# A change to a kernel

A Trainium2 kernel in raw Bass. Each change is traced through the code before it is run; then its result is given, and at the end why.

## The inputs

From the reference program:

~~~python
kernel_name = 'mk_macaron_d2_jaxref_r8_0cad33'
~~~

The reference program's inputs, by name, type and shape:

~~~text
L0_attn_x: float32 [4, 256, 512]
L0_attn_wq: float32 [512, 512]
L0_attn_wk: float32 [512, 128]
L0_attn_wv: float32 [512, 128]
L0_attn_wo: float32 [512, 512]
L0_ffn_gate_w: float32 [8, 512]
L0_ffn_base_w: float32 [512, 512]
L0_ffn_base_b: float32 [512]
L0_ffn_lora_A: float32 [8, 16, 512]
L0_ffn_lora_B: float32 [8, 512, 16]
L1_attn_in_proj_w: float32 [18560, 512]
L1_attn_conv_w: float32 [10240, 1, 4]
L1_attn_conv_b: float32 [10240]
L1_attn_dt_bias: float32 [128]
L1_attn_D: float32 [128]
L1_attn_norm_w: float32 [8192]
L1_attn_out_proj_w: float32 [512, 8192]
L1_ffn_W_gate: float32 [1376, 512]
L1_ffn_W_up: float32 [1376, 512]
L1_ffn_W_down: float32 [512, 1376]
~~~

## The kernel

This version passes the check below. Parts that the changes do not touch are left out, as marked.

~~~python
from contextlib import ExitStack
import numpy as np
import concourse.bass as bass
from concourse import mybir
ALU = mybir.AluOpType
ACT = mybir.ActivationFunctionType
F32 = mybir.dt.float32
F32R = mybir.dt.float32r
BF16 = mybir.dt.bfloat16
AX = mybir.AxisListType
P = 128
B, S, D = 4, 256, 512
KC = D // P
NT = B * S // P
# ... lines 15 to 17 left out
HALF0 = W0 // 2
NH, NKV, HD = 32, 8, 16
NQKV = (NH + 2 * NKV) * HD
F = 1376
NF = -(-F // P)
MH, MP, NG, NST = 128, 64, 8, 128
# ... lines 24 to 31 left out
PX, PBC = 7, 5
CP_BC = NG * TPG * PX
CP_DT = CP_BC + NG * 2 * PBC
CP_END = CP_DT + 1
def build(nc, x_in, w0_in, b0_in, lb_in, wqkv_in, wo_in, fa_in, fb_in, ma_in, mb_in, dtw_in, chp_in, cst_in, out):
    ctx = ExitStack()
    top = [-(-nc.sbuf_base // 64) * 64]
    def place(name, shape, dt, at=None):
        size = int(np.prod(shape[1:])) * (2 if dt == BF16 else 4)
        where = top[0] if at is None else at
        t = nc.alloc_sbuf_tensor_at(name, shape, dt, offset=where)
        if at is None:
            top[0] += -(-size // 32) * 32
        assert where + size <= nc.sbuf_usable_end, name
        return t
    x = place("x", [P, NT, D], F32)
    xTh = place("xTh", [P, KC, NT * P], F32R)
    xTl = place("xTl", [P, KC, NT * P], F32R)
# ... lines 50 to 56 left out
    slotA_at = top[0]
    wAh = place("wAh", [P, SLOTA, 512], F32R)
    wAl = place("wAl", [P, SLOTA, 512], F32R)
    slotB_at = top[0]
    wBh = place("wBh", [P, SLOTB, 512], F32R)
    wBl = place("wBl", [P, SLOTB, 512], F32R)
    rawA = place("rawA", [P, SLOTA, 512], F32, slotA_at + SLOTA * 512 * 4)
    rawB = place("rawB", [P, SLOTB, 512], F32, slotB_at + SLOTB * 512 * 4)
    region = top[0]
    wqh = place("wqh", [P, KC, NQKV], F32R, slotA_at)
# ... lines 67 to 72 stand in the diff
    negb = place("negb", [P, 4, P], BF16)
    w0h = place("w0h", [P, KC, W0], F32R)
    w0l = place("w0l", [P, KC, W0], F32R)
    lbh = place("lbh", [P, D], F32R)
    lbl = place("lbl", [P, D], F32R)
# ... lines 78 to 87 left out
    vv = place("vv", [P, NT, NKV, 3 * HD], F32)
    kT_at = top[0]
    kT = place("kT", [P, 2, NT * P], F32)
    kBD = [place("kBD0", [P, 2, 2, 4, 2 * P], F32R), place("kBD1", [P, 2, 2, 4, 2 * P], F32R, slotA_at)]
    w0raw = place("w0raw", [P, KC, W0], F32, kT_at)
    PS_SLOTS, RS = 5, 8
    pr_at = top[0]
    pr_a = place("pr_a", [P, 3, 2, 4, P], F32)
    pr_b = place("pr_b", [P, 2, 2, 4, P], F32, slotA_at + 16384)
    def probs(n):
# ... lines 98 to 103 stand in the diff
    def unit_heads(n, h):
        return range(4) if n % 16 < 8 else range(2 * h, 2 * h + 2)
    def second_halves(n):
        return 8 * (n // 16) + max(0, n % 16 - 7)
    LAG = 4
    wq_at = top[0]
    PT = place("PT", [P, 2, 4, 4, P], F32)
    wqraw = place("wqraw", [P, KC, NQKV], F32, wq_at)
    QK = (NH + NKV) * 2 * HD
    qk = place("qk", [P, 2, NH + NKV, 2 * HD], F32, pr_at)
# ... lines 114 to 121 stand in the diff
    top[0] = region
    gs = place("gs", [P, 2, 512], F32)
    hs = place("hs", [P, 2, 512], F32)
    hh = place("hh", [P, 2, 512], F32R)
    hl = place("hl", [P, 2, 512], F32R)
    top[0] = region
    dtt = place("dtt", [P, NT, MH], F32)
    ctok = place("ctok", [P, NT, MH], F32)
    wdt = place("wdt", [P, B, MH], F32)
    oacc_at = top[0]
    oacc = place("oacc", [P, NT, D], F32)
    csf = place("csf", [P, NT, P], F32, oacc_at)
    erow = place("erow", [P, B, P], F32, oacc_at + 4096)
# ... lines 135 to 139 left out
    cbO = place("cbO", [P, B, P], F32)
    xdt_at = top[0]
    xdt = place("xdt", [P, NT, P], F32)
    dA = place("dA", [P, NT, MH], F32, xdt_at)
    xo = place("xo", [P, B, P], F32)
    eb_at = top[0]
    eb = place("eb", [P, 2, 2, NT + B, P], F32)
    yT_at = top[0]
# ... lines 148 to 157 left out
    ps = ctx.enter_context(nc.psum_tensor("ps", [P, 8, 512], F32))
    scr = nc.dram_tensor("scr_decays", (MH, NT + B, P), F32, kind="Internal").ap()
# ... lines 160 to 168 left out
    w0_s = [sem(f"w0_loaded{kc}") for kc in range(KC)]
    lb_s, wq_s, wo_s, b0_s = (sem(n) for n in ("lb_loaded", "wqkv_loaded", "wo_loaded", "b0_loaded"))
    wres_hi, wres_lo = sem("resident_hi"), sem("resident_lo")
# ... lines 172 to 174 left out
    x_new = sem("x_tile_updated")
    ln_var, ln_rstd, ln_norm, ln_tp, ln_hi, ln_lo = (
        sem(n) for n in ("ln_variance", "ln_rstd", "ln_normalized", "ln_transposed", "ln_hi", "ln_lo"))
    dve_step = sem("dve_step")
    act_step = sem("act_step")
    l0_bias, l0_mm, l0_max, l0_exp, l0_lw = (sem(n) for n in ("l0_bias", "l0_products", "l0_max", "l0_exp", "l0_lw"))
    l0_lwt, l0_lwhi, l0_lwlo, l0_lora = (sem(n) for n in ("l0_lw_transposed", "l0_lw_hi", "l0_lw_lo", "l0_lora"))
    a_proj, a_v, a_rope, a_qkt, a_qt, a_kt = (
# ... lines 183 to 185 left out
    a_s, a_nm, a_exp, a_rc, a_p, a_tr, a_pt, a_pv, a_ohi, a_olo, a_o = (
        sem(n) for n in ("a_scores", "a_negmax", "a_exp", "a_recip", "a_probs", "a_probs_transposed", "a_probsT_ready",
# ... lines 188 to 217 left out
    XB = [0, 0, 8, 16, 24, 24 + NT * NG]
    A0M = 2 * 2 * NF
    A0G = A0M + 1
    NA_G = 2 + 2 * TPG
# ... lines 222 to 231 left out
    TBANK = YBANK
# ... lines 233 to 235 left out
    AHEAD = 4
    def ln_tile(k, t):
        return (k, t) if t < NT else (k + 1, t - NT)
# ... lines 239 to 280 left out
    def _(sp):
# ... lines 282 to 284 left out
        for kc in range(KC):
            sp.dma_start(w0raw[:, kc, :], w0_in[:, kc, :]).then_inc(w0_s[kc], 16)
# ... lines 287 to 293 left out
        def load_A(n, src, g=0, per=0):
# ... lines 295 to 303 left out
            sp.dma_start(rawA[:, slot, :], src).then_inc(rawA_s[slot], 16)
        def load_B(n, src, g=0, per=0):
# ... lines 306 to 312 left out
            sp.dma_start(rawB[:, slot, :], src).then_inc(rawB_s[slot], 16)
        def swiglu_loads(a0, b0, first):
            if first:
                sp.wait_ge(a_o, NT)
# ... lines 317 to 326 left out
        def mamba_A(i, g):
            src = ma_in[g * NA_G + i] if isinstance(g, int) else ma_in[bass.ds(g * NA_G + i, 1)].squeeze(0)
            load_A(A0G + i, src, g, NA_G)
        def mamba_B(i, g):
            src = mb_in[g * TPG + i] if isinstance(g, int) else mb_in[bass.ds(g * TPG + i, 1)].squeeze(0)
# ... lines 332 to 338 left out
        def step(v, g, last=False):
# ... lines 340 to 372 left out
        sp.dma_start(scr[:, NT:NT + B, :], erow[:, :, :]).then_inc(m_scr, 16)
# ... lines 374 to 382 left out
        for t in range(NT):
            sp.wait_ge(x_new, XB[5] + NT + t + 1)
# ... lines 385 to 387 left out
    def _(pool):
# ... lines 389 to 394 left out
        def split_lo(k, lo, raw, hi):
            pool.wait_ge(wres_hi, k + 1)
            nc.gpsimd.tensor_tensor(lo, raw, hi.bitcast(F32), ALU.subtract).then_inc(wres_lo, 1)
# ... lines 398 to 400 left out
        pool.wait_ge(w0_lo, KC)
# ... lines 402 to 405 left out
        def bias(i, k):
            for t in range(NT + AHEAD - 3):
                layer_rstd(*ln_tile(k, t + 3))
                if t < NT:
                    pool.wait_ge(ln_norm, 8 * k + t + 1)
                    pool.wait_ge(l0_lw, 8 * i + t + 1)
                    nc.gpsimd.tensor_tensor(x[:, t, :], x[:, t, :], bh[:, :], ALU.add).then_inc(l0_bias, 1)
# ... lines 413 to 436 left out
        for t in range(NT):
            if t == NT - 1:
                pool.wait_ge(a_proj, NT)
# ... lines 440 to 443 left out
            nc.gpsimd.tensor_tensor(qk[:, t % 2, 0:NH, HD:2 * HD].bitcast(F32R), qs[:, t % 2, :, :],
                                    qk[:, t % 2, 0:NH, 0:HD], ALU.subtract).then_inc(a_ql, 1)
# ... lines 446 to 499 left out
        def square(v, g, p):
            pool.wait_ge(m_yg, 2 * (g * TPG + v) + p + 1 + FREE)
            half = slice(512 * p, 512 * p + 512)
            y = gt[:, v % 2, half]
            if v == 0:
                pool.wait_ge(m_ss, g + FREE)
                nc.gpsimd.tensor_tensor(sq[:, half], y, y, ALU.mult).then_inc(m_sq, 1)
            else:
# ... lines 508 to 511 left out
                nc.gpsimd.tensor_tensor(sq[:, half], sq[:, half], sqt[:, :], ALU.add).then_inc(m_sq, 1)
# ... lines 513 to 516 left out
        def step(v, g, last=False, first=False):
# ... lines 518 to 529 left out
        def last_rstd(p):
            pool.wait_ge(m_var, NG + p + FREE)
            tiles = slice(4 * p, 4 * p + 4)
            nc.gpsimd.tensor_tensor(rstd[:, tiles], ss[:, tiles], cst[:, C_POW:C_POW + 4],
                                    ALU.pow).then_inc(m_rstd, 1)
        def finish():
            last_rstd(0)
            for t in range(AHEAD):
# ... lines 538 to 556 left out
    def _(act):
        def layer_hi(k, t, bank):
            act.wait_ge(ln_tp, 8 * k + t + 1)
            nc.scalar.activation(xTh[:, :, t * P:(t + 1) * P], ps[:, bank, :].rearrange("p (k t) -> p k t", k=KC),
                                 ACT.Copy).then_inc(ln_hi, 1)
        def normalise(k, t):
            a, n = t % 2, 8 * k + t
            act.wait_ge(ln_shift, SHIFTS[k] + t + 1)
            if n >= 2:
                act.wait_ge(ln_tp, n - 1)
            nc.scalar.activation(work[:, a, :], x[:, t, :], ACT.Identity, bias=bsh[:, a:a + 1],
                                 scale=brs[:, a:a + 1]).then_inc(ln_norm, 1)
        def w0_split(kc):
            act.wait_ge(w0_s[kc], 16)
            nc.scalar.activation(w0h[:, kc, :], w0raw[:, kc, :], ACT.Copy).then_inc(w0_hi, 1)
        def attention_constants():
            nc.scalar.activation(identb[:, :], ident, ACT.Copy).then_inc(act_step, 1)
            for j in range(4):
                nc.scalar.activation(negb[:, j, :], cst[:, C_NEG:C_NEG + P], ACT.Copy).then_inc(act_step, 1)
        w0_split(0)
        normalise(0, 0)
        w0_split(1)
        layer_hi(0, 0, 1)
        w0_split(2)
        w0_split(3)
        normalise(0, 1)
        act.wait_ge(lb_s, 16)
        nc.scalar.activation(lbh[:, :], lb_raw[:, :], ACT.Copy).then_inc(wres_hi, 1)
        def hi_A(n, g=0, per=0):
            act.wait_ge(rawA_s[n % SLOTA], g * (16 * per // SLOTA) + after_slot_fill(n, SLOTA))
            nc.scalar.activation(wAh[:, n % SLOTA, :], rawA[:, n % SLOTA, :], ACT.Copy).then_inc(A_hi, 1)
        def hi_B(n, g=0, per=0):
# ... lines 589 to 600 stand in the diff
                    n = 8 * i + t - 1
                    act.wait_ge(l0_lwt, n + 1)
                    if n >= 2:
                        act.wait_ge(l0_lora, n - 1)
                    nc.scalar.activation(lwTh[:, n % 2, :], ps[:, 0, 0:P], ACT.Copy).then_inc(l0_lwhi, 1)
                if 0 <= t < NT:
                    act.wait_ge(l0_max, 8 * i + t + 1)
                    nc.scalar.activation(e2[:, t % 2, :], v8[:, t % 2, 0:1], ACT.Exp, bias=v8[:, t % 2, 1:2],
# ... lines 609 to 611 left out
                if i == 0 and t == 2:
                    act.wait_ge(wq_s, 16)
                    nc.scalar.activation(wqh[:, :, :], wqraw[:, :, :], ACT.Copy).then_inc(wres_hi, 1)
                if i == 0 and t == 4:
                    act.wait_ge(wo_s, 16)
                    nc.scalar.activation(woh[:, :, :], worh[:, :, :], ACT.Copy).then_inc(wres_hi, 1)
# ... lines 618 to 622 left out
        def key_hi(b, j):
            rows = slice(32 * j, 32 * j + 32)
            act.wait_ge(a_kt, 2 * b + 2)
            act.wait_ge(pads, 2 + min(b, 1))
            if b >= 2:
                act.wait_ge(a_s, UNITS * (b - 1))
            nc.scalar.activation(kBD[b % 2][rows, 0, :, j, :], kT[rows, :, b * S:(b + 1) * S],
# ... lines 630 to 635 left out
                                     ACT.Copy).then_inc(a_qt, 1)
        for t in range(NT):
            if AHEAD <= t + 1 < NT:
                layer_hi(1, t + 1, 0)
# ... lines 640 to 646 stand in the diff
            act.wait_ge(a_rope, t + 1)
            if t >= 2:
                act.wait_ge(a_qkt, t - 1)
            nc.scalar.activation(qk[:, t % 2, 0:NH, 0:HD].bitcast(F32R), qs[:, t % 2, :, :],
# ... lines 651 to 653 left out
        def exps(n, h):
            m = unit(n, h)
            heads = unit_heads(n, h)
            wide = S if n % 16 >= 8 else P
            act.wait_ge(a_nm, m + 1)
# ... lines 659 to 665 stand in the diff
        for n in range(N + LAG + 2):
            n3 = n - LAG
            if 0 <= n3 < 16 * B and n3 % 16 >= 8:
                act.wait_ge(a_tr2, second_halves(n3))
                if n3 % 4 == 0:
# ... lines 671 to 682 stand in the diff
                b, s = n // 16, n % 16
                if n == 2:
                    act.wait_ge(a_qkt, NT - 1)
                elif n == 3:
# ... lines 687 to 695 left out
                if b + 1 < B and 3 <= s < 7:
                    key_hi(b + 1, s - 3)
        experts(1, 2)
        def swiglu(i, k, a0, b0):
            steps = ln_steps(i, k)
            for s in range(2 * NF):
# ... lines 702 to 711 left out
                if s in steps:
                    layer_hi(*steps[s], 2 - 2 * (n % 2))
# ... lines 714 to 728 left out
        def fetch_starts(to, g, n):
            heads = slice(2 * TPG * g, 2 * TPG * g + n) if isinstance(g, int) else bass.ds(g * (2 * TPG), n)
            nc.scalar.activation(to[:, :, :], ctok[:, :, heads], ACT.Copy).then_inc(m_par, 1)
        def param(slot, tile, which):
            at = TPG * PX + tile * PBC + which if tile < 2 else (tile - 2) // 2 * PX + which
            return gpar[:, slot, at:at + 1]
        def conv_start(g, c, slot):
# ... lines 736 to 739 left out
            elif n == 5:
# ... lines 741 to 744 left out
        def conv_silu(g, c):
            tile, half = c // 2, slice(512 * (c % 2), 512 * (c % 2) + 512)
            act.wait_ge(m_tap, 3 * conv_index(g, c) + 3)
            if tile < 2:
                dst = (bT, cT)[tile][:, half]
                if not (isinstance(g, int) and g == 0):
                    act.wait_ge(m_cb, g * B)
# ... lines 752 to 777 left out
        def decay_exp(v, g, p):
            act.wait_ge(m_neg, 2 * (g * TPG + v) + p + 1)
            e = eb[:, v % 2, :, 4 * p:4 * p + 4, :].rearrange("p h t q -> p h (t q)")
            nc.scalar.activation(e, e, ACT.Exp, scale=-1.0).then_inc(m_exp, 1)
        def y_hi(g, v, p):
# ... lines 783 to 785 left out
            half = slice(512 * p, 512 * p + 512)
            nc.scalar.activation(yTh[:, v % 2, half], gt[:, v % 2, half], ACT.Copy,
                                 scale=param(0, 2 + 2 * v, 6)).then_inc(m_yhi, 1)
        def step(v, g, last=False, first=False):
# ... lines 790 to 865 left out
        def dt_act(p, i):
# ... lines 867 to 875 left out
            elif i == 2:
                nc.scalar.activation(dts[:, 2, cols], dts[:, 1, cols], ACT.Exp, scale=-1.0).then_inc(m_dts, 1)
# ... lines 878 to 896 left out
        def end_decays():
            act.wait_ge(m_ends, 2)
            nc.scalar.activation(wdt[:, :, :], wdt[:, :, :], ACT.Exp).then_inc(m_u, 1)
# ... lines 900 to 954 left out
        nc.scalar.activation(erow[:, :, :], csf[:, 1:NT:2, :], ACT.Exp).then_inc(m_erow, 1)
# ... lines 956 to 969 left out
    def _(dve):
# ... lines 971 to 975 left out
        def layer_stats(k, t):
            s = t % 2
            if k == 0:
                dve.wait_ge(x_in_s[t], 16)
            else:
                dve.wait_ge(x_new, XB[k] + t + 1)
            link(nc.vector.bn_stats(bst[:, s, :], x[:, t, :]))
            link(nc.vector.bn_aggr(bmv[:, s, :], bst[:, s, :]))
            nc.vector.tensor_scalar(brs[:, s:s + 1], bmv[:, s, 1:2], EPS, None, ALU.add).then_inc(ln_var, 1)
        def layer_norm(k, t):
# ... lines 986 to 989 left out
            nc.vector.tensor_scalar(work[:, s, :], x[:, t, :], bmv[:, s, 0:1], brs[:, s:s + 1],
                                    ALU.subtract, ALU.mult).then_inc(ln_norm, 1)
        def shift(k, t):
            a, n = t % 2, 8 * k + t
            dve.wait_ge(ln_rstd, n + 1)
            if n >= 2:
                dve.wait_ge(ln_norm, n - 1)
            nc.vector.tensor_scalar(bsh[:, a:a + 1], bmv[:, a, 0:1], brs[:, a:a + 1], -1.0, ALU.mult,
                                    ALU.mult).then_inc(ln_shift, 1)
        def layer_lo(k, t, bank):
            dve.wait_ge(ln_hi, 8 * k + t + 1)
            cols = slice(t * P, (t + 1) * P)
            nc.vector.tensor_tensor(xTl[:, :, cols], ps[:, bank, :].rearrange("p (k t) -> p k t", k=KC),
                                    xTh[:, :, cols].bitcast(F32), ALU.subtract).then_inc(ln_lo, 1)
        def layer(k, first, end, bank, update=None):
            for t in range(first, end + 2):
                if update and t < NT:
                    update(t)
                if t < NT:
                    layer_stats(k, t)
                if first <= t - 1 < NT:
# ... lines 1011 to 1027 stand in the diff
                layer_lo(0, 0, 1)
                w0_rest(2)
# ... lines 1030 to 1046 stand in the diff
                    m = t - 2
                    dve.wait_ge(l0_lora, 8 * i + m + 1)
                    dve.wait_ge(l0_bias, 8 * i + m + 1)
                    nc.vector.scalar_tensor_tensor(out=x[:, m, 0:HALF0], in0=ps[:, 2 + m % 3, 0:HALF0], scalar=0.5,
                                                   in1=x[:, m, 0:HALF0], op0=ALU.mult, op1=ALU.add)
                    nc.vector.scalar_tensor_tensor(out=x[:, m, HALF0:D], in0=ps[:, 5 + m % 3, 0:D - HALF0], scalar=0.5,
                                                   in1=x[:, m, HALF0:D], op0=ALU.mult,
                                                   op1=ALU.add).then_inc(x_new, 1)
# ... lines 1055 to 1059 left out
                if 0 <= t < NT:
                    s, bank = t % 2, 5 + t % 3
                    logits = ps[:, bank, W0 - E - HALF0:W0 - HALF0]
                    dve.wait_ge(l0_mm, 8 * i + t + 1)
# ... lines 1064 to 1070 left out
                    nc.vector.tensor_scalar(dn[:, s, 0:1], e2[:, s, :], 1.0, 0.5, ALU.add, ALU.mult)
# ... lines 1072 to 1074 left out
                    link(nc.vector.tensor_tensor(oh[:, s, 2, :], oh[:, s, 0, :], oh[:, s, 1, :], ALU.add))
                    if 8 * i + t >= 2:
                        dve.wait_ge(l0_lwt, 8 * i + t - 1)
                    nc.vector.scalar_tensor_tensor(
                        out=lw[:, s, :].rearrange("p (e r) -> p e r", e=E),
                        in0=ps[:, bank, D - HALF0:D - HALF0 + E * R].rearrange("p (e r) -> p e r", e=E),
# ... lines 1081 to 1084 left out
        def rope(t):
            dve.wait_ge(a_proj, t + 1)
            if t >= 1:
                dve.wait_ge(a_rope, t)
            if t >= 2:
                dve.wait_ge(a_qkt, t - 1)
                dve.wait_ge(a_ql, t - 1)
            c = t % 2
            cos, sin = (cst[:, at + HD * c:at + HD * (c + 1)] for at in (C_COS, C_SIN))
# ... lines 1094 to 1100 stand in the diff
                    last = nc.vector.tensor_tensor(
                        rs[:, h0:h0 + nh, 8 * o:8 * o + 8], src[:, :, 8 - 8 * o:16 - 8 * o],
                        sin[:, 8 * o:8 * o + 8].unsqueeze(1).to_broadcast([P, nh, 8]), ALU.mult)
            link(last)
            nc.vector.tensor_tensor(qs[:, t % 2, 0:24, :], qs[:, t % 2, 0:24, :], rs[:, 0:24, :], ALU.add)
            nc.vector.tensor_tensor(qs[:, t % 2, 24:32, :], rk[:, 0:8, :], rs[:, 24:32, :], ALU.add)
            nc.vector.tensor_tensor(qk[:, t % 2, NH:NH + NKV, :].rearrange("p h (w d) -> p h w d", w=2),
                                    rk[:, 8:16, :].unsqueeze(2).to_broadcast([P, NKV, 2, HD]),
                                    rs[:, 32:40, :].unsqueeze(2).to_broadcast([P, NKV, 2, HD]),
                                    ALU.add).then_inc(a_rope, 1)
        def attention():
            dve.wait_ge(wres_lo, 9)
            dve.wait_ge(ln_norm, 8 + AHEAD)
            layer_stats(1, AHEAD)
            layer_norm(1, AHEAD)
            layer_stats(1, AHEAD + 1)
            def keys(t):
                dve.wait_ge(a_qkt, t + 1)
                nc.vector.tensor_scalar(kT[:, :, t * P:(t + 1) * P], ps[:, 1, 0:256].rearrange("p (a t) -> p a t", a=2),
                                        HD ** -0.5, None, ALU.mult).then_inc(a_kt, 1)
            def negated_max(n, h):
# ... lines 1122 to 1128 stand in the diff
                    layer_lo(1, t + 1, 0)
                if AHEAD + 2 <= t + 3 < NT:
                    layer_stats(1, t + 3)
                if AHEAD + 1 <= t + 2 < NT:
                    layer_norm(1, t + 2)
# ... lines 1134 to 1136 left out
            N = 16 * B
            for n in range(N + LAG + 4):
                if n < N:
                    negated_max(n, 0)
                if 0 <= n - LAG < N:
                    n3 = n - LAG
# ... lines 1143 to 1147 left out
                if n < N and n % 16 >= 8:
                    negated_max(n, 1)
                if 0 <= n - 1 < N:
                    n1 = n - 1
                    dve.wait_ge(a_exp, unit(n1, 1 if n1 % 16 >= 8 else 0) + 1)
                    if n1 >= RS:
                        dve.wait_ge(a_p, n1 - RS + 1)
                    nc.vector.reciprocal(rc[:, n1 % RS, :], sm[:, n1 % RS, :]).then_inc(a_rc, 1)
                if n == 3:
                    keys(NT - 1)
# ... lines 1158 to 1170 stand in the diff
            steps = ln_steps(i, k)
            if i == 0:
                dve.wait_ge(ln_norm, 8 * k + AHEAD)
                layer_stats(k, AHEAD)
                layer_norm(k, AHEAD)
                layer_stats(k, AHEAD + 1)
            for s in range(2 * NF):
                n = 2 * NF * i + s
                if i == 1 and s == 1:
                    for t in range(AHEAD + 2, NT):
# ... lines 1181 to 1187 left out
                if s in steps:
                    layer_lo(*steps[s], 2 - 2 * (n % 2))
# ... lines 1190 to 1192 left out
                if s in steps:
# ... lines 1194 to 1196 left out
                    if t % 4 < 2:
                        layer_stats(kn, t + 2)
                if s == NF and i == 0:
                    layer_stats(k + 1, 0)
                    layer_norm(k + 1, 0)
                    layer_stats(k + 1, 1)
                if s % NF == NF - 1 and (i, s) != (0, 2 * NF - 1):
                    dve.wait_ge(m_out, DN[i] + s + 1)
                    for q in range(4):
                        t = 4 * (s // NF) + q
                        nc.vector.scalar_tensor_tensor(out=x[:, t, :], in0=ps[:, 4 + q, :], scalar=0.5, in1=x[:, t, :],
                                                       op0=ALU.mult, op1=ALU.add).then_inc(x_new, 1)
        def param(g, tile, which):
            if tile < 2:
                at = CP_BC + tile * PBC + which
                per = 2 * PBC
            else:
                at = (tile - 2) // 2 * PX + which
                per = TPG * PX
            if isinstance(g, int):
                at = at + g * per
                return chp[:, at:at + 1]
            return chp[:, bass.ds(g * per + at, 1)]
        def taps(g, c, which=(1, 2, 3)):
            n = conv_index(g, c)
            acc = conv_acc(g, c).rearrange("p (b l) -> p b l", b=2)
            src = ps[:, chunk_bank(g, c), :].rearrange("p (b l) -> p b l", b=2)
            for j in which:
# ... lines 1225 to 1228 left out
                nc.vector.scalar_tensor_tensor(out=acc[:, :, j:S], in0=src[:, :, 0:S - j],
                                               scalar=param(g, c // 2, 3 - j), in1=acc[:, :, j:S],
                                               op0=ALU.mult, op1=ALU.add).then_inc(m_tap, 1)
        def mask_cb(g, b):
            bank = CBANK[b % 2]
            dve.wait_ge(m_cb, B * g + b + 1)
# ... lines 1235 to 1237 left out
        def scale_x(v, g, p):
            k = g * TPG + v
            dve.wait_ge(m_tr, 2 * k + p + 1)
            h = slice(2 * k, 2 * k + 2) if isinstance(g, int) else bass.ds(2 * k, 2)
            src = ps[:, TBANK[p], :].rearrange("p (t h d) -> p t h d", t=4, h=2)
# ... lines 1243 to 1247 left out
        def decay_off(v, g, p):
# ... lines 1249 to 1257 left out
            if v == 0:
                dve.wait_ge(m_cbm, B * (g + 1))
# ... lines 1260 to 1267 left out
        def skip(g, v, p):
            k = 2 * (g * TPG + v) + p
            half = slice(512 * p, 512 * p + 512)
            dve.wait_ge(m_y, k + 1 + FREE)
            nc.vector.scalar_tensor_tensor(out=xc[:, v % 2, half], in0=xc[:, v % 2, half],
                                           scalar=param(g, 2 + 2 * v, 5), in1=ps[:, YBANK[p], :], op0=ALU.mult,
                                           op1=ALU.add).then_inc(m_yx, 1)
        def gate(g, v, p):
            k = 2 * (g * TPG + v) + p
            half = slice(512 * p, 512 * p + 512)
# ... lines 1278 to 1281 left out
        def y_lo(g, v, p):
            half = slice(512 * p, 512 * p + 512)
# ... lines 1284 to 1287 left out
        def update(g, t):
# ... lines 1289 to 1291 left out
            nc.vector.scalar_tensor_tensor(out=x[:, t, :], in0=oacc[:, t, :], scalar=rstd[:, t:t + 1],
                                           in1=x[:, t, :], op0=ALU.mult, op1=ALU.add).then_inc(x_new, 1)
        def evacuate(v, g, t):
# ... lines 1295 to 1297 left out
            if j == 0:
                if not (isinstance(g, int) and g == 0):
                    update(g - 1, t)
                    dve.wait_ge(x_new, g * NT + XB[4] + t + 1)
                nc.vector.tensor_copy(oacc[:, t, :], ps[:, OBANK[t % 3], :]).then_inc(m_osum, 1)
            else:
                dve.wait_ge(m_osum, 32 * g + done - 8 + FREE)
                nc.vector.tensor_tensor(oacc[:, t, :], ps[:, OBANK[t % 3], :], oacc[:, t, :],
                                        ALU.add).then_inc(m_osum, 1)
        def mean_square(g, bank):
            dve.wait_ge(m_ss, g + 1 + FREE)
            nc.vector.tensor_scalar(ss[:, :], ps[:, bank, 0:NT], 1.0 / GROUP, EPS, ALU.mult,
                                    ALU.add).then_inc(m_var, 1)
        def last_mean_square(p):
            dve.wait_ge(m_ss, NG + p + FREE)
            nc.vector.tensor_scalar(ss[:, 4 * p:4 * p + 4], ps[:, SBANK[p], 0:4], 1.0 / GROUP, EPS, ALU.mult,
                                    ALU.add).then_inc(m_var, 1)
        def last_evacuate(t):
# ... lines 1316 to 1318 left out
            nc.vector.tensor_tensor(oacc[:, t, :], ps[:, FBANK[t], :], oacc[:, t, :], ALU.add).then_inc(m_osum, 1)
        def finish():
# ... lines 1321 to 1328 left out
            for t in range(AHEAD):
# ... lines 1330 to 1333 left out
                if t >= 2:
                    dve.wait_ge(ln_norm, 8 * 5 + t - 1)
# ... lines 1336 to 1346 left out
            dve.wait_ge(ln_norm, 8 * 5 + AHEAD)
# ... lines 1348 to 1353 left out
        def step(v, g, last=False, first=False):
# ... lines 1355 to 1408 left out
        def add_down(t):
            nc.vector.scalar_tensor_tensor(out=x[:, t, :], in0=ps[:, t, :], scalar=0.5, in1=x[:, t, :],
                                           op0=ALU.mult, op1=ALU.add).then_inc(x_new, 1)
# ... lines 1412 to 1446 left out
        layer_lo(4, 7, 5)
# ... lines 1448 to 1456 left out
        for b in range(B):
# ... lines 1458 to 1484 left out
    def _(pe):
        def mm(o, l, r, start, end, **kw):
            return nc.tensor.matmul(o, l, r, start=start, stop=end, **kw)
        def product(o, lh, ll, rh, rl, start=True, end=True, **kw):
            passes = [(a, b) for l, r in ((lh, rh), (lh, rl), (ll, rh)) for a, b in zip(l, r)]
            for n, (a, b) in enumerate(passes):
                last = mm(o, a, b, start and n == 0, end and n == len(passes) - 1, **kw)
            return last
        def layer_transpose(k, t, bank, single):
            pe.wait_ge(ln_norm, 8 * k + t + 1)
            need = 8 * k + t + (0 if single else -1)
            if need >= 1:
                pe.wait_ge(ln_lo, need)
            for kc in range(KC):
                last = nc.tensor.transpose(ps[:, bank, kc * P:(kc + 1) * P], work[:, t % 2, kc * P:(kc + 1) * P], ident)
            last.then_inc(ln_tp, 1)
        def xT(t):
            cols = slice(t * P, (t + 1) * P)
            return [xTh[:, kc, cols] for kc in range(KC)], [xTl[:, kc, cols] for kc in range(KC)]
        def experts(i, k):
            def lora(m):
                n = 8 * i + m
                pe.wait_ge(l0_lwlo, n + 1)
                if n == 0:
                    pe.wait_ge(wres_lo, 1)
                for q, (a, w) in enumerate(((lwTh, lbh), (lwTh, lbl), (lwTl, lbh))):
                    mm(ps[:, 2 + m % 3, 0:HALF0], a[:, n % 2, :], w[:, 0:HALF0], False, q == 2, skip_group_check=True)
                    last = mm(ps[:, 5 + m % 3, 0:D - HALF0], a[:, n % 2, :], w[:, HALF0:D], False, q == 2,
                              skip_group_check=True)
                last.then_inc(l0_lora, 1)
            def weighted(m):
                n = 8 * i + m
                pe.wait_ge(l0_lw, n + 1)
# ... lines 1518 to 1524 stand in the diff
                if 0 <= t < NT:
                    if early:
                        pe.wait_ge(ln_hi, 1)
                    else:
                        pe.wait_ge(ln_lo, 8 * k + t + 1)
                    if t >= 3:
                        pe.wait_ge(x_new, XB[k] + 8 * (k > 0) + t - 2)
                    xh, xl = xT(t)
                    passes = [(a, w, kc) for a, w in ((xh, w0h), (xh, w0l), (xl, w0h)) for kc in range(KC)]
                    for n, (a, w, kc) in enumerate(passes):
                        if early and n < KC:
                            pe.wait_ge(w0_hi, kc + 1)
                        elif early and n < 2 * KC:
                            pe.wait_ge(w0_lo, kc + 1)
                        elif early and n == 2 * KC:
                            pe.wait_ge(ln_lo, 1)
                        if early and n == 2 * KC:
                            layer_transpose(k, 1, 1, True)
# ... lines 1543 to 1545 left out
                            weighted(t - 1)
                        for half in range(2):
                            last = mm(ps[:, (2, 5)[half] + t % 3, 0:HALF0], a[kc],
                                      w[:, kc, half * HALF0:(half + 1) * HALF0], n == 0, n == len(passes) - 1)
                    last.then_inc(l0_mm, 1)
# ... lines 1551 to 1558 stand in the diff
            pe.wait_ge(wres_lo, 9)
            pe.wait_ge(act_step, 5)
            pe.wait_ge(x_new, XB[1] + NT)
            def head_transposes(t):
                pe.wait_ge(a_rope, t + 1)
# ... lines 1564 to 1567 left out
                for m in range(10):
                    bank, at = ((6 + m // 4), m % 4) if m < 8 else (1, m - 8)
                    last = nc.tensor.transpose(ps[:, bank, at * P:(at + 1) * P],
# ... lines 1571 to 1573 left out
            def scores(n, h):
                b, s = n // 16, n % 16
                qc, tt, r = s // 8, s // 4 % 2, s % 4
                m = unit(n, h)
                if m >= 4:
# ... lines 1579 to 1585 stand in the diff
                    last = mm(to, q, kBD[b % 2][:, 1, tt, :, 0:P], False, True)
# ... lines 1587 to 1594 stand in the diff
                    last = nc.tensor.transpose(ps[:, 6 + kc, j * P:(j + 1) * P], probs(n)[:, kc, j, :], ident)
                last.then_inc((a_tr, a_tr2)[kc], 1)
# ... lines 1597 to 1612 stand in the diff
            for n in range(N + LAG + 3):
                if n < N:
                    b, s = n // 16, n % 16
                    if s == 0:
# ... lines 1617 to 1621 left out
                    elif n == 2:
# ... lines 1623 to 1627 left out
                if n == LAG:
                    pe.wait_ge(a_qt, 2 * NT)
                    pe.wait_ge(a_kt, NT)
                if n >= LAG + 1 and (n - LAG - 1) % 4 == 3 and n - LAG - 1 < N:
                    u = (n - LAG - 1) // 4
# ... lines 1633 to 1636 left out
                    if u >= 1:
                        pe.wait_ge(a_olo, u)
                    terms = [(kc, par) for kc in range(qc + 1) for par in range(2)]
                    for q, (kc, par) in enumerate(terms):
                        for j in range(4):
                            cols = slice(HD, 3 * HD) if par == 0 else slice(0, 2 * HD)
                            last = mm(ps[32 * j:32 * j + 32, 1, 0:256], vv[:, 2 * b + kc, 4 * tt + j, cols],
                                      PT[:, kc, par:4:2, j, :], q == 0, q == len(terms) - 1,
                                      tile_position=(0, 32 * j))
                    last.then_inc(a_pv, 1)
                n3 = n - LAG
                if 0 <= n3 < N:
# ... lines 1649 to 1651 left out
                    prob_transposes(n3, 0)
                if n < N and n % 16 >= 8:
                    scores(n, 1)
                if 0 <= n3 < N and n3 % 16 >= 8:
# ... lines 1656 to 1669 stand in the diff
            s = n % SLOTA
            v = [w[:, s, :].rearrange("p (k c) -> p k c", k=KC) for w in (wAh, wAl)]
            return [v[0][:, kc, :] for kc in range(KC)], [v[1][:, kc, :] for kc in range(KC)]
        def swiglu(i, k, a0, b0):
# ... lines 1674 to 1677 left out
            else:
                pe.wait_ge(x_new, XB[k] + NT)
            for s in range(2 * NF + 1):
                n = 2 * NF * i + s
                if s < 2 * NF:
                    half = s // NF
                    if s % NF == 0:
                        pe.wait_ge(ln_lo, 8 * k + 4 + 4 * half)
                    if s - 1 in steps:
                        kn, t = steps[s - 1]
                        pe.wait_ge(ln_lo, 8 * kn + t + 1)
                    if n >= 2:
                        pe.wait_ge(f_h, n - 1)
                    for u in range(2):
# ... lines 1692 to 1694 left out
                        cols = slice(512 * half, 512 * half + 512)
                        last = product(ps[:, 2 * (n % 2) + u, :], wh, wl, [xTh[:, kc, cols] for kc in range(KC)],
                                       [xTl[:, kc, cols] for kc in range(KC)])
                        last.then_inc(f_gu, 1)
                if s in steps:
                    pe.wait_ge(f_g, n)
                    layer_transpose(*steps[s], 2 - 2 * (n % 2), True)
                if s == 2 * NF and i == 0:
                    chunk(0, 0)
                if s >= 1:
                    m = s - 1
                    nb = b0 + m
                    if m % NF == 0 and (m > 0):
                        pe.wait_ge(x_new, XB[k] + 8 + 4)
# ... lines 1709 to 1711 left out
                    for q in range(4):
                        cols = slice(q * P, (q + 1) * P)
                        last = product(ps[:, 4 + q, :], [hh[:, slot, cols]], [hl[:, slot, cols]],
# ... lines 1715 to 1717 left out
        def in_chunk(g, c):
            tile, half = c // 2, c % 2
            n = A0G + tile
            pe.wait_ge(A_lo, g * NA_G + n + 1)
            if g == 0 and c < 8:
# ... lines 1723 to 1725 left out
                elif c == 2:
                    pe.wait_ge(f_g, 2 * NF)
                elif c == 6:
                    pe.wait_ge(m_dts, 1)
                elif c % 2:
                    pe.wait_ge(ln_lo, 40)
# ... lines 1732 to 1748 left out
        def bc(g, b):
            bank = CBANK[b % 2]
            if b >= 2:
                pe.wait_ge(m_cbm, B * g + b - 1)
# ... lines 1753 to 1758 left out
            mm(ps[:, bank, 256:384], bT[:, o + P:o + S], cT[:, o + P:o + S], True, True).then_inc(m_cb, 1)
# ... lines 1760 to 1787 left out
        def out_products(v, g, half):
# ... lines 1789 to 1792 left out
            pe.wait_ge(m_ylo, 2 * k + half + 1 + FREE)
            for t in range(4 * half, 4 * half + 4):
                if t == 0:
                    pe.wait_ge(m_osum, 32 * g + 8 * j - 1 + FREE)
                elif t in (1, 2):
# ... lines 1798 to 1800 left out
                    if v == TPG - 1:
                        pe.wait_ge(m_cbm, B * (g + 2))
# ... lines 1803 to 1815 left out
        def step(v, g, last=False, first=False):
# ... lines 1817 to 1893 left out
        def dt_product(p):
            wh, wl = wA(A0M)
            cols = slice(512 * p, 512 * p + 512)
            product(ps[:, (3, 6)[p], :], wh, wl, [xTh[:, kc, cols] for kc in range(KC)],
                    [xTl[:, kc, cols] for kc in range(KC)]).then_inc(m_dtp, 1)
# ... lines 1899 to 1934 left out
        pe.wait_ge(x_new, XB[4] + NT)
        pe.wait_ge(ln_lo, 40)
# ... lines 1937 to 1987 left out
def kernel(**inputs):
# ... lines 1989 to 2001 left out
    heads = [(4 * t + j) * 4 + r for t in range(2) for r in range(4) for j in range(4)]
# ... lines 2003 to 2042 left out
~~~

## The check

Each version is built for the chip and then run in the instruction-level simulator with its race detector on. The run must end, and the outputs must be finite and agree with the reference within bounds. A version can fail by a data race, a semaphore race, a deadlock, NaN or inf, wrong values, a read of memory that it has not written, or a refusal by the build. The simulator fills memory that was never written with NaN and refuses most reads of bytes that still belong to an earlier tile. The race detector takes semaphore waits and drains, with what follows from them, as order. Queue order serves between TensorE's matmuls and transposes, except in the row-tile case below; on another engine it does not order a compute instruction's write after an earlier compute instruction's read, whatever the distance. It also counts as data races, when nothing orders them, two engines on one PSUM bank and 32-partition quadrant, reads included; two matmuls from different row tiles of one tiling mode into one bank and quadrant; and two Pool instructions in which different Q7 cores both read or both write the same 16 partitions, the cores being counted from each operand's start partition. A wait on an engine's compute instruction covers its earlier compute instructions. Most reads of SBUF or PSUM bytes last written under another tensor's name are refused, padding included.

## Change 1, to the kernel above

~~~diff
--- before.py
+++ after.py
@@ -67,6 +67,7 @@
     wql = place("wql", [P, KC, NQKV], F32R, slotA_at + KC * NQKV * 4)
     woh = place("woh", [P, KC, D], F32R, slotB_at)
     wol = place("wol", [P, KC, D], F32R, slotB_at + KC * D * 4)
+    oT_at = top[0]
     worh = place("wo_raw", [P, KC, D], F32)
     lb_raw = place("lb_raw", [P, D], F32)
     identb = place("identb", [P, P], BF16)
@@ -98,6 +99,19 @@
         k = n % PS_SLOTS
         return pr_b[:, k] if k < 2 else pr_a[:, k - 2]
     UNITS = 24
+    PROJ = 10
+    def proj_piece(n):
+        t = (n - LAG - PROJ) // 8
+        k = (n - LAG - PROJ) % 8
+        if t < 0 or t >= NT or k >= 6 or (t == NT - 1 and k > 0):
+            return None
+        return t, range(12) if t == NT - 1 else range(2 * k, 2 * k + 2)
+    def score_bank(m):
+        return 2 + (m + 2) % 4
+    def proj_bank(t, m):
+        return (4, 7)[m] if t == 0 else 2 + 2 * ((t + 1) % 2) + m
+    def head_bank(k, t):
+        return 3 + t if k == 2 and t < 2 else 1
     def unit(n, h=0):
         b, s = n // 16, n % 16
         return UNITS * b + (s if s < 8 else 8 + 2 * (s - 8) + h)
@@ -114,8 +128,8 @@
     qs = place("qs", [P, 2, NH, HD], F32, pr_at + 2 * QK * 4)
     rs = place("rs", [P, NH + NKV, HD], F32, pr_at + 2 * QK * 4 + 2 * NH * HD * 4)
     rk = place("rk", [P, NH // 2, HD], F32, pr_at + 2 * QK * 4 + (3 * NH + NKV) * HD * 4)
-    oTh = place("oTh", [P, 4, P], F32R)
-    oTl = place("oTl", [P, 4, P], F32R)
+    oTh = place("oTh", [P, 8, P], F32R, oT_at)
+    oTl = place("oTl", [P, 8, P], F32R, oT_at + 8 * P * 4)
     nm = place("nm", [P, 4, 4], F32)
     sm = place("sm", [P, RS, 4], F32)
     rc = place("rc", [P, RS, 4], F32)
@@ -589,12 +603,8 @@
             act.wait_ge(rawB_s[n % SLOTB], g * (16 * per // SLOTB) + after_slot_fill(n, SLOTB))
             nc.scalar.activation(wBh[:, n % SLOTB, :], rawB[:, n % SLOTB, :], ACT.Copy).then_inc(B_hi, 1)
         def experts(i, k):
-            if i == 1:
-                normalise(k, 0)
-                normalise(k, 1)
-                layer_hi(k, 0, 1)
             for t in range(NT + AHEAD - 1):
-                layer_hi(*ln_tile(k, t + 1), 1)
+                layer_hi(*ln_tile(k, t + 1), head_bank(k, t + 1))
                 if t + 2 < NT + AHEAD:
                     normalise(*ln_tile(k, t + 2))
                 if 0 <= t - 1 < NT:
@@ -640,7 +650,7 @@
             act.wait_ge(a_proj, t + 1)
             act.wait_ge(pads, 1)
             nc.scalar.activation(vv[:, t, :, HD:2 * HD],
-                                 ps[:, 3 + 2 * (t % 2), 256:384].rearrange("p (h d) -> p h d", d=HD),
+                                 ps[:, proj_bank(t, 1), 256:384].rearrange("p (h d) -> p h d", d=HD),
                                  ACT.Copy).then_inc(a_v, 1)
             if t >= 1:
                 queries(t - 1)
@@ -659,7 +669,7 @@
             for i, j in enumerate(heads):
                 last = nc.scalar.activation(
                     probs(n)[:, 0:wide // P, j, :],
-                    ps[:, 2 + m % 4, i * wide:(i + 1) * wide].rearrange("p (c k) -> p c k", k=P), ACT.Exp,
+                    ps[:, score_bank(m), i * wide:(i + 1) * wide].rearrange("p (c k) -> p c k", k=P), ACT.Exp,
                     bias=nm[:, m % 4, i:i + 1], accum_out=sm[:, n % RS, j:j + 1])
             last.then_inc(a_exp, 1)
         N = 16 * B
@@ -671,12 +681,18 @@
                     act.wait_ge(a_pv, n3 // 4)
                 nc.scalar.activation(PT[:, 1, n3 % 4, :, :], ps[:, 7, :].rearrange("p (j q) -> p j q", j=4),
                                      ACT.Copy).then_inc(a_pt2, 1)
+            if n == N + 2:
+                normalise(2, 0)
+            elif n == N + 3:
+                normalise(2, 1)
+            elif n == N + 4:
+                layer_hi(2, 0, head_bank(2, 0))
             if n >= LAG + 2 and (n - LAG - 2) % 4 == 3:
                 u = (n - LAG - 2) // 4
                 act.wait_ge(a_pv, u + 1)
-                if u >= 2:
-                    act.wait_ge(a_o, u // 2)
-                nc.scalar.activation(oTh[:, 2 * (u % 2):2 * (u % 2) + 2, :],
+                if u >= 4:
+                    act.wait_ge(a_o, u // 2 - 1)
+                nc.scalar.activation(oTh[:, 2 * (u % 4):2 * (u % 4) + 2, :],
                                      ps[:, 1, 0:256].rearrange("p (k t) -> p k t", k=2),
                                      ACT.Copy).then_inc(a_ohi, 1)
             if n < 16 * B:
@@ -1011,17 +1027,20 @@
                     layer_norm(k, t - 1)
                 if t - 2 >= first:
                     layer_lo(k, t - 2, bank + t % 2)
+        def statistics(k, t):
+            if 8 * k + t >= 2:
+                dve.wait_ge(ln_norm, 8 * k + t - 1)
+            layer_stats(k, t)
+        def add_attention(t):
+            dve.wait_ge(a_o, t + 1)
+            nc.vector.tensor_tensor(x[:, t, :], ps[:, 0, :], x[:, t, :], ALU.add).then_inc(x_new, 1)
         def experts(i, k):
             def w0_rest(kc):
                 dve.wait_ge(w0_hi, kc + 1)
                 nc.vector.tensor_tensor(w0l[:, kc, :], w0raw[:, kc, :], w0h[:, kc, :].bitcast(F32),
                                         ALU.subtract).then_inc(w0_lo, 1)
-            def statistics(k, t):
-                if 8 * k + t >= 2:
-                    dve.wait_ge(ln_norm, 8 * k + t - 1)
-                layer_stats(k, t)
-            statistics(k, 0)
             if i == 0:
+                statistics(k, 0)
                 shift(0, 0)
                 w0_rest(0)
                 w0_rest(1)
@@ -1030,17 +1049,13 @@
                 statistics(0, 1)
                 w0_rest(3)
                 shift(0, 1)
-            else:
-                statistics(k, 1)
-                shift(k, 0)
-                shift(k, 1)
-            statistics(k, 2)
-            if i == 1:
-                layer_lo(k, 0, 1)
+                statistics(k, 2)
             for t in range(NT + AHEAD - 1):
+                if i == 1 and t == 1:
+                    add_attention(NT - 1)
                 if t + 2 < NT + AHEAD:
                     shift(*ln_tile(k, t + 2))
-                layer_lo(*ln_tile(k, t + 1), 1)
+                layer_lo(*ln_tile(k, t + 1), head_bank(k, t + 1))
                 if t + 3 < NT + AHEAD:
                     statistics(*ln_tile(k, t + 3))
                 if 0 <= t - 2 < NT:
@@ -1094,7 +1109,7 @@
             for m, (h0, nh) in enumerate(((0, 24), (24, 16))):
                 if m == 1:
                     dve.wait_ge(a_v, t + 1)
-                src = ps[:, 2 + 2 * (t % 2) + m, 0:nh * HD].rearrange("p (h d) -> p h d", d=HD)
+                src = ps[:, proj_bank(t, m), 0:nh * HD].rearrange("p (h d) -> p h d", d=HD)
                 t1 = qs[:, t % 2, 0:24, :] if m == 0 else rk[:, :, :]
                 nc.vector.tensor_tensor(t1, src, cos.unsqueeze(1).to_broadcast([P, nh, HD]), ALU.mult)
                 for o in range(2):
@@ -1122,7 +1137,8 @@
                 m = unit(n, h)
                 heads = len(unit_heads(n, h))
                 dve.wait_ge(a_s, m + 1)
-                nc.vector.tensor_reduce(nm[:, m % 4, 0:heads], ps[:, 2 + m % 4, :].rearrange("p (j k) -> p j k", j=heads),
+                nc.vector.tensor_reduce(nm[:, m % 4, 0:heads],
+                                        ps[:, score_bank(m), :].rearrange("p (j k) -> p j k", j=heads),
                                         op=ALU.max, axis=AX.X, negate=True).then_inc(a_nm, 1)
             for t in range(NT):
                 if AHEAD <= t + 1 < NT:
@@ -1158,13 +1174,23 @@
                 if n >= LAG + 2 and (n - LAG - 2) % 4 == 3:
                     u = (n - LAG - 2) // 4
                     dve.wait_ge(a_ohi, u + 1)
-                    at = 2 * (u % 2)
+                    at = 2 * (u % 4)
                     nc.vector.tensor_tensor(oTl[:, at:at + 2, :], ps[:, 1, 0:256].rearrange("p (k t) -> p k t", k=2),
                                             oTh[:, at:at + 2, :].bitcast(F32), ALU.subtract).then_inc(a_olo, 1)
-                if n >= LAG + 4 and (n - LAG - 4) % 8 == 7:
-                    t = (n - LAG - 4) // 8
-                    dve.wait_ge(a_o, t + 1)
-                    nc.vector.tensor_tensor(x[:, t, :], ps[:, 0, :], x[:, t, :], ALU.add).then_inc(x_new, 1)
+                t = (n - LAG - PROJ - 6) // 8
+                if (n - LAG - PROJ - 6) % 8 == 0 and 0 <= t < NT - 1:
+                    add_attention(t)
+                if n == N:
+                    statistics(2, 0)
+                elif n == N + 1:
+                    statistics(2, 1)
+                elif n == N + 2:
+                    shift(2, 0)
+                    shift(2, 1)
+                elif n == N + 3:
+                    statistics(2, 2)
+                elif n == N + LAG + 3:
+                    layer_lo(2, 0, head_bank(2, 0))
         attention()
         experts(1, 2)
         def swiglu(i, k):
@@ -1518,7 +1544,7 @@
                 if n >= 1:
                     pe.wait_ge(l0_lwlo, n)
                 nc.tensor.transpose(ps[:, 0, 0:P], lw[:, n % 2, :], ident).then_inc(l0_lwt, 1)
-            for t in range(-1, NT + AHEAD - 1):
+            for t in range(-1 if i == 0 else 1, NT + AHEAD - 1):
                 early = i == 0 and t == 0
                 if t + 1 < NT + AHEAD and not early:
                     layer_transpose(*ln_tile(k, t + 1), 1, True)
@@ -1551,8 +1577,28 @@
                 elif t == NT:
                     lora(t - 2)
                     weighted(t - 1)
+                    if i == 0:
+                        pe.wait_ge(wres_lo, 6)
+                        pe.wait_ge(x_new, XB[k] + 6)
+                        project(0)
                 elif t == NT + 1:
                     lora(t - 2)
+        def project(t):
+            pe.wait_ge(ln_lo, 8 + t + 1)
+            xh, xl = xT(t)
+            for m in range(2):
+                w = slice(384 * m, 384 * m + 384)
+                last = product(ps[:, proj_bank(t, m), 0:384], xh, xl, [wqh[:, kc, w] for kc in range(KC)],
+                               [wql[:, kc, w] for kc in range(KC)])
+            last.then_inc(a_proj, 1)
+        def first_expert_tile(k):
+            pe.wait_ge(ln_lo, 8 * k + 1)
+            xh, xl = xT(0)
+            for half in range(2):
+                w = slice(half * HALF0, (half + 1) * HALF0)
+                last = product(ps[:, (2, 5)[half], 0:HALF0], xh, xl, [w0h[:, kc, w] for kc in range(KC)],
+                               [w0l[:, kc, w] for kc in range(KC)])
+            last.then_inc(l0_mm, 1)
         pe.wait_ge(cst_in_s, 16)
         experts(0, 0)
         def attention():
@@ -1579,7 +1625,7 @@
                     pe.wait_ge(a_exp, m - 3)
                 t = 2 * b + qc
                 q = (xTh, xTl)[tt][:, r, t * P:(t + 1) * P]
-                to = ps[:, 2 + m % 4, :]
+                to = ps[:, score_bank(m), :]
                 if qc == 0:
                     mm(to, identb[:, :], negb[:, :, :].rearrange("p j k -> p (j k)"), True, False)
                     mm(to, q, kBD[b % 2][:, 0, tt, :, 0:P], False, False)
@@ -1587,8 +1633,9 @@
                 else:
                     hi, lo = (kBD[b % 2][:, z, tt, 2 * h:2 * h + 2, :].rearrange("p j k -> p (j k)") for z in range(2))
                     mm(to, q, hi, True, False)
-                    mm(to.rearrange("p (j k) -> p j k", j=2)[:, :, P:S], identb[:, :], negb[:, 0:2, :], False, False)
-                    last = mm(to, q, lo, False, True)
+                    mm(to, q, lo, False, True)
+                    last = mm(to.rearrange("p (j k) -> p j k", j=2)[:, :, P:S], identb[:, :], negb[:, 0:2, :], False, True,
+                              skip_group_check=True)
                 last.then_inc(a_s, 1)
             def prob_transposes(n, kc):
                 for j in range(4):
@@ -1597,16 +1644,11 @@
             for t in range(NT):
                 if AHEAD <= t + 1 < NT:
                     layer_transpose(1, t + 1, 0, True)
-                pe.wait_ge(ln_lo, 8 + t + 1)
                 if t >= 2:
                     pe.wait_ge(a_rope, t - 1)
                     pe.wait_ge(a_v, t - 1)
-                xh, xl = xT(t)
-                for m in range(2):
-                    w = slice(384 * m, 384 * m + 384)
-                    last = product(ps[:, 2 + 2 * (t % 2) + m, 0:384], xh, xl, [wqh[:, kc, w] for kc in range(KC)],
-                                   [wql[:, kc, w] for kc in range(KC)])
-                last.then_inc(a_proj, 1)
+                if t >= 1:
+                    project(t)
                 if t >= 1:
                     head_transposes(t - 1)
             N = 16 * B
@@ -1656,14 +1698,24 @@
                     if n3 > 8:
                         pe.wait_ge(a_pt2, second_halves(n3) - 1)
                     prob_transposes(n3, 1)
-                if n >= LAG + 3 and (n - LAG - 3) % 8 == 7:
-                    t = (n - LAG - 3) // 8
-                    pe.wait_ge(a_olo, 2 * t + 2)
-                    if t >= 1:
-                        pe.wait_ge(x_new, XB[2] + t)
-                    ts = range(4)
-                    product(ps[:, 0, :], [oTh[:, q, :] for q in ts], [oTl[:, q, :] for q in ts],
-                            [woh[:, q, :] for q in ts], [wol[:, q, :] for q in ts]).then_inc(a_o, 1)
+                if n == N + 3:
+                    pe.wait_ge(a_exp, UNITS * B)
+                    layer_transpose(2, 0, head_bank(2, 0), True)
+                elif n == N + 5:
+                    layer_transpose(2, 1, head_bank(2, 1), False)
+                    first_expert_tile(2)
+                if proj_piece(n):
+                    t, passes = proj_piece(n)
+                    if passes[0] == 0:
+                        pe.wait_ge(a_olo, 2 * t + 2)
+                        if t >= 1:
+                            pe.wait_ge(x_new, XB[2] + t)
+                    for q in passes:
+                        c = 4 * (t % 2) + q % 4
+                        last = mm(ps[:, 0, :], (oTh, oTh, oTl)[q // 4][:, c, :], (woh, wol, woh)[q // 4][:, q % 4, :],
+                                  q == 0, q == 11)
+                    if passes[-1] == 11:
+                        last.then_inc(a_o, 1)
         attention()
         experts(1, 2)
         def wA(n):
~~~

### Trace

1. Diff in order.
 - `oT_at`: oTh/oTl grow to 8 slots and are laid over `wo_raw`.
 - Helpers: `proj_piece`, `score_bank`, `proj_bank`, `head_bank`.
 - ACT `experts`: the i==1 head is removed and `head_bank` is used. `a_v` reads `proj_bank(t,1)` and exps read `score_bank`.
 - ACT attention: adds normalise(2,0), normalise(2,1) and layer_hi(2,0) at n=66, 67, 68. The oTh slot becomes u%4 with wait `a_o >= u//2-1`.
 - DVE: `statistics` and `add_attention` move out. In experts(1), `add_attention(NT - 1)` sits at t==1. rope, negated_max and oTl are re-indexed. Layer 2 statistics, shifts and lo go into the attention loop.
 - PE: the experts(1) loop starts at t=1, project(0) goes into experts(0), and `first_expert_tile` is added. The mask matmul moves last, and the output product is cut into pieces in bank 0.

2. oTh over wo_raw. oTh is 8*128*4 = 4096 bytes and oTl is another 4096, while wo_raw is 4*512*4 = 8192, so the fit is exact. Could the wo split still be reading? PE passes `pe.wait_ge(wres_lo, 9)` before any `a_pv`, and ACT writes oTh only after `a_pv`. Writes and reads both use the oTh/oTl names. That wait closes it.

3. project(0), banks 4 and 7, at PE t=8 of experts(0). Expert tile 5 used 2+5%3=4 and 5+5%3=7. Its DVE update is x_new 6, and `pe.wait_ge(x_new, XB[k] + 6)` asks for exactly that. lora(6) used banks 2,5; lora(7) at t=9 uses 3,6. `ln_lo >= 9` comes from DVE t=7, which does not need PE t=8. The count `wres_lo >= 6` depends on pool lines left out. The printed total is 9, with lb first. No fault is shown.

4. Later projections. t=1 uses 2,3 after x_new 8. t=2 uses 4,5 after a_rope 1, and rope(0) read bank 4. t=3 uses 2,3 after a_rope 2, and t=7 uses 2,3. head_transposes(0) writes bank 7 after a_rope 1, and rope's second part waits for `a_v`, so both readers of bank 7 are done. Scores m=0..3 go to 4,5,2,3: tile 6's banks first, tile 7's after, the old order shifted by two. Consistent.

5. Mask order. `mm(to, q, hi, True, False)` sets all 512 columns, lo adds and ends the group, and the mask adds onto columns P:S with start False and `skip_group_check=True`. The bits remain set, so it accumulates, as the Trainium skill's PSUM page states for a matmul without first_mm. The sum has the same terms. Legal.

6. Output slots. u=0..3 use 0,2,4,6; u=4 waits a_o 1, which is t=0, the previous user of slots 0..3; u=6 waits a_o 2. u=15 waits a_o 6, and t=5 used slots 4..7. oTl follows `a_ohi`, hence the same wait. PE reads 4*(t%2)+q%4, which matches.

7. Pieces. t=0 runs at n=14..19. a_olo 2 comes from DVE n=13, fed by PE n=12. add_attention(0) is at DVE n=20. t=1 waits x_new 9 at PE n=22. t=6 runs n=62..67 and its add is at n=68. t=7 runs whole at n=70, inside range(71), waiting x_new 15 and a_olo 16 (DVE n=69). No cycle appears.

8. Layer 2 head. DVE n=64,65 compute statistics and n=66 shifts. The shift needs pool rstd; that pool order is left out, but pool's last probabilities need only a_rc 64 from DVE n=64. ACT n=66 normalises tile 0. PE n=67 waits a_exp 96 and transposes to bank 3, free since m=95 used 2+97%4=3. ACT n=68 gives hi, and DVE n=71 gives lo. PE n=69 transposes tile 1 to bank 4, then waits `ln_lo >= 17`. DVE n=70,71 need nothing from PE n=69 or 70, so it proceeds. xTh tile 0 held queries, but PE's scores precede the transpose that layer_hi waits for. first_expert_tile fills banks 2 and 5 and raises l0_mm to 9. That is sound.

9. The moved add is `dve.wait_ge(a_o, t + 1)` followed by a read of `ps[:, 0, :]` for tile 7. Formerly this came at the end of DVE's attention loop, before any expert work; now DVE does the whole t=0 trip of experts(1) first. Who next writes bank 0? `weighted(m)`: `nc.tensor.transpose(ps[:, 0, 0:P], lw[:, n % 2, :], ident)`. For i=1, m=0, n=8, its waits are `l0_lw >= 9` and `l0_lwlo >= 8`. The latter belongs to layer 0. l0_lw 9 is the router weight of tile 0, produced in DVE's t=0 trip, ahead of add_attention(7) at t=1.

10. Could another PE wait cover that read? PE starts experts(1) at t=1:
 - layer_transpose(2,2) waits ln_norm 19, whose shift(2,2) is in DVE t=0, and ln_lo 18, from layer_lo(2,1) in DVE t=0.
 - The product for t=1 waits `ln_lo >= 18` again.
 - `if t >= 3: pe.wait_ge(x_new, ...)` does not apply at t=1.
 - weighted(0) is called inside that product as `weighted(t - 1)`.

 The three lines before that call are left out, but they sit in a shared, unchanged loop; every printed wait leads only to DVE's t=0 trip. x_new 16 is needed by no PE instruction before the transpose.

11. Timing agrees with the missing edge. PE can be well inside t=1's matmuls once ln_lo 18 arrives, while DVE still computes tile 0's weights. When l0_lw reaches 9, PE may transpose into bank 0 columns 0:128 just as DVE begins its 512-column read of the same bank. That is an unordered read and write across two engines, and a bank conflict on all four quadrants. The Trainium skill's PSUM page says such accesses need a semaphore guard by bank × quadrant. If the write lands first, x tile 7 also takes wrong numbers.

12. Remaining places. Bank 1 for tile 2's transpose comes after a_olo 16. Bank 3 for tile 1's products comes after ln_lo 18, and bank 4 for tile 2 after ln_lo 19. None adds a fault.

13. Weighing: no printed line leads to a hang or a refusal. The unordered pair on bank 0, DVE's add_attention(7) against PE's weighted(0) of the second expert layer, is missing its edge on every schedule. The expected result is a data race report there. The residual doubt is the left-out lines around the weighted call.

Verdict before the run: it fails with a data race (chance of passing: 8 in 100).

### Result

The version failed with a data race.

~~~text
PsumBankConflict: PSUM bank conflict (core 0): PE WRITE(ps) and the earlier DVE READ(ps) both use PSUM bank 0, partitions 0-31, and nothing orders them: the earlier instruction is DVE instruction #534 and engine PE is only synchronized with DVE instructions through #533.
Prior Instruction I-9173 : DVE TensorTensor wait:S[a_out_projected]>=8 out=[dt.float32@x_49_set+3584:[[4096, 128], [1, 512]]] in=[dt.float32@ps_set:[[4096, 128], [1, 512]], dt.float32@x_49_set+3584:[[4096, 128], [1, 512]]] op=AluOpType.add  update:S[x_tile_updated]++1
Current Instruction I-15824 :  PE Matmult wait:S[l0_lw_lo]>=8 out=[dt.float32@ps_set:[[4096, 128], [1, 128]]] in=[dt.float32@cst_52_set:[[976, 128], [1, 128]], dt.float32@lw_84_set:[[256, 128], [1, 128]]] start_tensor_calc=True stop_tensor_calc=True is_transpose=True tile_size=(128, 128) tile_position=(0, 0)  update:S[l0_lw_transposed]++1
~~~

## Trying a fix

Steps 9 to 11 found this fault. DVE #534 is `add_attention(7)`, waiting `a_o >= 8`; PE I-15824 is the transpose in `weighted(0)`, covering DVE only through #533. PE needs `x_new >= 16` there; a wait beside the transpose keeps the add's new place.

~~~diff
--- before.py
+++ after.py
@@ -1544,4 +1544,6 @@
                 if n >= 1:
                     pe.wait_ge(l0_lwlo, n)
+                if n == NT:
+                    pe.wait_ge(x_new, XB[2] + NT)
                 nc.tensor.transpose(ps[:, 0, 0:P], lw[:, n % 2, :], ident).then_inc(l0_lwt, 1)
             for t in range(-1 if i == 0 else 1, NT + AHEAD - 1):
~~~

`XB[2] + NT` is 16, the count that `add_attention(7)` itself raises, so its read of bank 0 ends before the transpose. No cycle appears: that add needs `a_o >= 8`, which PE raises at n=70, and follows only DVE's t=0 trip, whose `l0_mm >= 9` comes from `first_expert_tile`. Expert updates start at t=2, so none can fill the count early. The remaining risk is a later fault in layer 2 that this report hid. Chance of passing: 88 in 100.

The patched version passed the check.

The patched version passed, so the added wait orders the transpose after the add; it was not run on a chip. It cures the fault, and the add keeps its place in the t = 1 trip. Calling `add_attention(NT - 1)` at t = 0, ahead of the `l0_mm` wait, would likely do too; no run tested that.

## Why change 1 failed

The check's rule decides the case: two engines on one PSUM bank and quadrant need an order. Before the change, DVE made the add in its attention loop at n = 71, ahead of `experts(1, 2)`, so PE's `l0_lw` wait covered it. A chip is exposed too (not run): by the Trainium skill's PSUM page an overlap raises a collision error and mostly corrupts the reader's data.

The trace in hindsight. The trace's forecast was right, and by the true cause. Steps 9 and 10 decided it and hold: they found bank 0's next writer, then traced each printed PE wait back to DVE's t = 0 trip. Step 9 placed `l0_lw` 9 in that trip although the line with its increment is left out; the message's #533 and #534 agree. Step 10 left open three unseen lines before the `weighted` call; the message shows that they give no order. Steps 3 and 8 leaned on unseen pool lines for `wres_lo` and for the shift's rstd. The patched version keeps those parts unchanged, which settles them for the check.

To carry over. When a PSUM read is moved later on its engine, find the bank's next access by another engine and check that some wait at or before it on that engine, directly or through other engines, is met only after the moved read; a wait on an earlier instruction of the reading engine does not by itself cover the read.
